# A change to a kernel

A Trainium2 kernel in raw Bass. Each change is traced through the code before it is run; then its result is given, and at the end why.

## The inputs

From the reference program:

~~~python
kernel_name = 'mk_audio_tower_d2_tok_audfeat512_r4_273de5'
~~~

The reference program's inputs, by name, type and shape:

~~~text
x: float32 [32, 250, 64]
L0_tok_W0: float32 [128, 256]
L0_tok_b0: float32 [128]
L0_tok_W1: float32 [128, 512]
L0_tok_b1: float32 [128]
L0_tok_W2: float32 [128, 1024]
L0_tok_b2: float32 [128]
L0_tok_pos: float32 [1, 250, 128]
L0_attn_A_real: float32 [64]
L0_attn_A_imag: float32 [64]
L0_attn_B_mat: float32 [64, 128]
L0_attn_C_mat: float32 [128, 64]
L0_attn_D_vec: float32 [128]
L0_ffn_Wg: float32 [128, 16]
L0_ffn_bg: float32 [16]
L0_ffn_We: float32 [16, 128, 128]
L0_ffn_be: float32 [16, 128]
L1_attn_Wq: float32 [128, 128]
L1_attn_bq: float32 [128]
L1_attn_Wk: float32 [128, 128]
L1_attn_bk: float32 [128]
L1_attn_Wv: float32 [128, 128]
L1_attn_bv: float32 [128]
L1_attn_Wa: float32 [128, 128]
L1_attn_ba: float32 [128]
L1_ffn_switch_w: float32 [16, 128]
L1_ffn_switch_b: float32 [16]
L1_ffn_expert_w: float32 [16, 128, 128]
L1_ffn_expert_b: float32 [16, 128]
~~~

## The kernel

This version passes the check below. Parts that the changes do not touch are left out, as marked.

~~~python
from contextlib import ExitStack
import concourse.bass as bass
from concourse import mybir
ALU = mybir.AluOpType
ACT = mybir.ActivationFunctionType
AX_X = mybir.AxisListType.X
F32 = mybir.dt.float32
BF16 = mybir.dt.bfloat16
I32 = mybir.dt.int32
P = 128
B = 32
S_IN = 250
D_IN = 64
PATCH = 16
L = S_IN - PATCH + 1
BU = 2
W = BU * L
U = B // BU
NTOK = B * L
TAPS = PATCH // 2
XT = S_IN - 1
N_STATE = 64
E = 16
LN_EPS = 1e-5
ATTN_EPS = 1e-6
TILE = 128
TPB = 2
LP = TPB * TILE
NT = BU * TPB
CAP = int(1.2 * NTOK / E)
EM = CAP // P
# ... lines 32 to 35 left out
NSLOT = FILLS * FILL * P
HEAD = U * NT * P - NTOK
ROW = P + 3
RES_BUFS = 4
NOWHERE = 1.0e6
DT = 0.01
DAMP_MIN = 0.0005
LN_EXP = "natural_log_exp_and_others"
# ... lines 44 to 50 stand in the diff
    [(f"level{s}", 32) for s in LEVELS] + [("first_wins", NT * E), ("expert_id", E), ("slot_of", NT), ("token", NT)]
C_OFF = {}
# ... lines 53 to 56 left out
def kernel_body(nc, ins, slots, out):
    ctx = ExitStack()
    with ctx:
        def sb(name, shape, dt=F32):
            return ctx.enter_context(nc.sbuf_tensor(name, shape, dt))
# ... lines 62 to 66 left out
        def const(name):
            a, b = C_OFF[name]
            return cst[:, a:b]
# ... lines 70 to 76 left out
        cols = sb("cols", [P, 16])
# ... lines 78 to 88 left out
        rstd = sb("rstd", [P, W])
# ... lines 90 to 99 left out
        be0 = sb("be0", [E, P])
        gs = sb("gs", [B, 8 * E])
        gT = sb("gT", [E, B])
# ... lines 103 to 106 left out
        wsel = [sb(f"wsel{i}", [P, BU, P]) for i in range(2)]
        ffn = sb("ffn", [P, W])
        wqkav = sb("wqkav", [P, 4, P])
        bv = sb("bv", [P, P])
        u3 = [sb(f"u3{i}", [P, BU, LP]) for i in range(2)]
# ... lines 112 to 115 left out
        qs = [sb(f"qs{i}", [P, BU * LP]) for i in range(2)]
        prod = {n: sb(f"prod{n}", [P, BU * LP // n]) for n in (2, 4, 8, 16, 32, 64)}
        near = sb("near", [P, NT, 32])
# ... lines 119 to 140 stand in the diff
        plain = [sb(f"plain{i}", [P, NT, P]) for i in range(2)]
        empty = sb("empty", [P, FILL, ROW])
# ... lines 143 to 157 left out
        bk = [p[:, i, :] for p in pair for i in range(2)]
        near_ps, far_ps = pair[1], pair[2]
        names = """
# ... lines 161 to 164 left out
            gate_pe gate_dve gate_act pick_ready wsel0 wsel1
            ffn_y ffn_done h2 h2T h2_ready stats3 agg3 log3 rstd3 u3_normed u3T u3_ready
# ... lines 167 to 175 stand in the diff
        names += [f"done{i}" for i in range(RES_BUFS)]
        s = {n: sem(n) for n in names}
        def units(eng, body, depth):
            for u in range(U + depth):
                body(u, u % 2)
        def live(u, k=0):
            return not isinstance(u, int) or 0 <= u - k < U
        def need(eng, name, value):
            if not isinstance(value, int) or value > 0:
                eng.wait_ge(s[name], value)
        def dma_slot(eng, name, u, par):
            each = 16 * (NT if name == "sent" else 2)
            eng.wait_ge(s[f"{name}{par}"], u // 2 * each if isinstance(u, int) else (u - par) * (each // 2))
        def seg(t, u):
            return t[:, bass.ds(u * W + (HEAD if t is h else 0), W)]
        def by_token(u):
            return h[:, bass.ds(u * (NT * P), NT * P)].rearrange("p (m f) -> p m f", m=NT)
        def two(ap):
            return ap.rearrange("p (b t) -> p b t", b=BU)
# ... lines 195 to 202 left out
        def _(sp):
# ... lines 204 to 261 left out
            for par in range(2):
                sp.wait_ge(s[f"sent{par}"], 16 * NT * U // 2)
                sp.wait_ge(s[f"plain_out{par}"], 32 * U // 2)
            sp.wait_ge(s["pads_ready"], PADS)
            for e in range(E):
                sp.dma_start(rows[e], slots[e * CAP:e * CAP + EM * P, :].rearrange("(p m) c -> p m c", m=EM))\
                  .then_inc(s[f"rows_in{e}"], 16)
                if e % 2:
                    for half in range(2):
                        first = (e - 1 + half) * CAP + EM * P
# ... lines 272 to 274 left out
        def _(pool):
            pool.memset(empty[:, :, :], 0.0).then_inc(s["empty_ready"], 1)
            pool.wait_ge(s["empty_ready"], 1)
            pool.memset(empty[:, :, ROW - 1:ROW].bitcast(I32), int(NOWHERE)).then_inc(s["empty_ready"], 1)
            for t in q + k:
                pool.memset(t[:, :, L:LP], 0.0).then_inc(s["pads_ready"], 1)
            for t in a:
                pool.memset(t[:, :, L:LP], 1.0).then_inc(s["pads_ready"], 1)
# ... lines 283 to 285 left out
            pool.memset(cand[:, :, E:E + 1], 0.5).then_inc(s["pads_ready"], 1)
            pool.memset(attn[:, :, :, :], 0.0).then_inc(s["pads_ready"], 1)
            pool.memset(rests[:, :, 0:ROW - 1], 0.0).then_inc(s["pads_ready"], 1)
            pool.memset(rests[:, :, ROW - 1:ROW].bitcast(I32), int(NOWHERE)).then_inc(s["pads_ready"], 1)
            for t in rest_ut:
                pool.memset(t[:, :, :], 0.0).then_inc(s["pads_ready"], 1)
            for t in rest_res:
# ... lines 293 to 307 stand in the diff
            def scatter(e):
                need(pool, "res_ready", e + 1)
                for m in range(EM):
                    pool.indirect_dma_start(
                        out=out, out_offset=bass.IndirectOffsetOnAxis(ap=rows[e][:, m, P + 2:P + 3].bitcast(I32), axis=0),
# ... lines 313 to 320 left out
            for par in range(2):
                pool.wait_ge(s[f"plain_out{par}"], 32 * U // 2)
# ... lines 323 to 332 left out
        def _(pe):
# ... lines 334 to 339 left out
            def conv(u, par, a, b):
                for j in range(a, b):
                    mm = pe.matmul(psH[par][:, 0:W], wconv[:, j, :], xin[par][:, :, 2 * j:2 * j + L],
# ... lines 343 to 345 left out
            def body(u, par):
# ... lines 347 to 365 left out
                if live(v):
                    need(pe, "sq1", v + 1)
                    need(pe, "std1", v)
                    pe.matmul(psV[:, 0:W], const("mean"), sq[:, :], start=True, stop=True).then_inc(s["var1"], 1)
                if live(u):
                    conv(u, par, 4, 6)
                if live(y):
                    need(pe, "sq2_ready", y + 1)
                    need(pe, "std2_ready", y)
                    pe.matmul(psV2[:, 0:W], const("mean"), sq2[:, :], start=True, stop=True).then_inc(s["var2"], 1)
                if live(u):
                    conv(u, par, 6, 7)
                if live(v):
                    need(pe, "u1_ready", v + 1)
                    need(pe, "vin_ready", v)
                    pe.matmul(psB[:, 0:W], ssm_in[:, :], u1[:, :], start=True, stop=True).then_inc(s["bu"], 1)
# ... lines 382 to 388 left out
            pe.wait_ge(s["msum_ready"], U)
            pe.wait_ge(s["h0"], U)
            pe.wait_ge(s["vin_ready"], U)
            pe.wait_ge(s["h1"], U)
            pe.matmul(gps[0:B, 0:E], msum[:, :], wg[:, :], start=True, stop=True).then_inc(s["gate_pe"], 1)
            pe.wait_ge(s["gate_dve"], 2)
            pe.matmul(bk[1][0:E, 0:B], gs[:, 3 * E:4 * E], const("ident")[0:B, 0:B], start=True, stop=True)
            pe.matmul(bk[2][0:1, 0:B], pick_f[:, :], const("ident")[0:B, 0:B], start=True, stop=True)\
# ... lines 397 to 403 stand in the diff
            def near_level(n, b, kk, qq):
                for m in range(TPB):
                    for g in range(4):
                        at = b * LP + m * TILE + 32 * g
                        mm = pe.matmul(near_at(n, b)[32 * g:32 * g + 32, m * 32:m * 32 + 32],
                                       kk[:, at:at + 32], qq[:, at:at + 32], start=True, stop=True)
                return mm
            def far_level(b, kk, qq, size):
                for m in range(b * TPB, b * TPB + TPB):
                    for at in range(0, TILE, 2 * size):
                        c = m * TILE + at
                        mm = pe.matmul(far_ps[at:at + size, 0, c + size:c + 2 * size], kk[:, c:c + size],
                                       qq[:, c + size:c + 2 * size], start=True, stop=True)
                return mm
            def turned(dst, src, m):
                b, second = m // TPB, m % TPB
                n = L - TILE if second else TILE
                c = b * L + second * TILE
                return pe.transpose(dst[0:n, m * P:(m + 1) * P], src[:, c:c + n], const("ident"))
            def body(u, par):
# ... lines 424 to 430 stand in the diff
                    need(pe, "grown", v_ * LV + n)
                    for b in range(BU):
                        if size < 32:
# ... lines 434 to 449 stand in the diff
                    need(pe, "cross_placed", y + 1)
                    need(pe, "v_ready", y + 1)
                    for b in range(BU):
                        pe.matmul(far_ps[:, b, 0:P + 1], attn[:, b, 0, :], v[yp][:, b * TPB, :], start=True, stop=True)
                        pe.matmul(far_ps[:, b, P + 1:2 * P + 2], attn[:, b, 1, :], v[yp][:, b * TPB, :],
                                  start=True, stop=False)
                        mm = pe.matmul(far_ps[:, b, P + 1:2 * P + 2], attn[:, b, 2, :], v[yp][:, b * TPB + 1, :],
                                       start=False, stop=True)
# ... lines 458 to 533 stand in the diff
                    pe.matmul(bk[7][:, 96:96 + NT * E], upper_bf[:, :], oh[:, 0:NT * E], start=True, stop=False,
                              skip_group_check=True)
                    for d in range(1, NT + 1):
# ... lines 537 to 542 stand in the diff
            pe.wait_ge(s["grown"], U * LV)
            for c in range(4):
# ... lines 545 to 551 stand in the diff
                pe.wait_ge(s[f"rows_in{e}"], 16)
                need(pe, "ut_ready", e - 1)
                for m in range(EM):
                    mm = pe.transpose(bk[4 + e % 2][:, m * P:(m + 1) * P], rows[e][:, m, 0:P], const("ident"))
                mm.then_inc(s["rowsT"], 1)
            def expert(e):
                need(pe, "ut_ready", e + 1)
                need(pe, "res_part", e - 1)
                for m in range(EM):
                    mm = pe.matmul(bk[6 + e % 2][:, m * P:(m + 1) * P], ut[e % 2][:, m, :], wexp_c[:, e, :],
                                   start=True, stop=True)
                mm.then_inc(s["expert_y"], 1)
            def turn_rest(t):
                pe.wait_ge(s[f"rest_in{t}"], 32)
                need(pe, "rest_ut_ready", t - 1)
                pe.transpose(bk[t % 2][:, 0:P], rests[:, t, 0:P], const("ident")).then_inc(s["restT"], 1)
            def expert_rest(t):
                need(pe, "rest_ut_ready", t + 1)
                need(pe, "rest_part", t - 1)
                for half in range(2):
                    mm = pe.matmul(bk[2 + t % 2][:, 0:P], rest_ut[t % 2][:, half, :], wexp_c[:, 2 * t + half, :],
                                   start=(half == 0), stop=(half == 1))
                mm.then_inc(s["rest_y"], 1)
# ... lines 575 to 584 left out
        def _(act):
            def body(u, par):
# ... lines 587 to 602 left out
                if live(y):
# ... lines 604 to 608 left out
                    act.activation(rstd2[:, :], std2[:, :], ACT.Exp, scale=-0.5).then_inc(s["rstd2_ready"], 1)
            act.preload_act_table_set("sqrt_and_others")
            act.dma_start(xin[0][:, :, :], ins["x2"][:, 0:BU, :]).then_inc(s["x0"], 16)
            act.dma_start(cols[:, :], ins["cols"]).then_inc(s["cols_in"], 16)
# ... lines 613 to 620 left out
            act.activation(gs[:, 2 * E:3 * E], gs[:, E:2 * E], ACT.Exp).then_inc(s["gate_act"], 1)
            act.wait_ge(s["gate_dve"], 4)
            act.wait_ge(s["pads_ready"], PADS)
            def rstd_of(n, stage, t):
                need(act, f"agg{stage}", n + 1)
                act.activation(t["log"][:, :], t["agg"][:, :, 1], ACT.Ln, bias=eps[:, :]).then_inc(s[f"log{stage}"], 1)
                need(act, f"log{stage}", n + 1)
                act.activation(t["rstd"][:, :], t["log"][:, :], ACT.Exp, scale=-0.5).then_inc(s[f"rstd{stage}"], 1)
            def body(u, par):
                w, v_, y = u - 1, u - 2, u - 3
                wp, yp = 1 - par, 1 - par
                if live(u):
                    need(act, "ffn_y", u + 1)
                    need(act, "h2", u)
                    for b in range(BU):
                        at = bass.ds(u * BU + b, 1)
# ... lines 637 to 645 stand in the diff
                if live(u):
                    need(act, "h2T", u + 1)
                    ht = by_token(u).rearrange("p (b t) f -> p b t f", b=BU)
# ... lines 649 to 669 stand in the diff
                    for g in range(4):
# ... lines 671 to 685 stand in the diff
                        act.copy(attn[lo:lo + n, :, 0:3:2, lo + n:lo + 2 * n],
                                 far_ps[lo:lo + n, 0, :].rearrange("p (b t c) -> p b t c", b=BU, t=TPB)
                                 [:, :, :, lo + n:lo + 2 * n]).then_inc(s["far_placed"], 1)
                    need(act, "lv128", v_ + 1)
                    act.copy(attn[:, :, 1, :], far_ps[:, 1, 0:BU * P].rearrange("p (b c) -> p b c", b=BU))\
                       .then_inc(s["cross_placed"], 1)
                if live(u):
                    need(act, "u3T", u + 1)
                    act.copy(u3[par][:, :, :].rearrange("p b t -> p (b t)"), bk[6]).then_inc(s["u3_ready"], 1)
                if live(y):
# ... lines 696 to 698 left out
                    for m in range(NT):
                        pl = act.activation(plain[yp][:, m, :], pay[yp][:, m, 0:P], ACT.Identity,
                                            scale=r0["gain"][:, m:m + 1], bias=r0["lift"][:, m:m + 1])
                    pl.then_inc(s["plain_ready"], 1)
            units(act, body, 4)
            for c in range(4):
                need(act, "wexp_mm", c + 1)
                act.copy(wexp_c[:, 4 * c:4 * c + 4, :].rearrange("p e f -> p (e f)"), bk[c]).then_inc(s["wexp_ready"], 1)
            def turn_rows(e):
                need(act, "rowsT", e + 1)
                need(act, "expert_y", e - 1)
                act.copy(ut[e % 2][:, :, :].rearrange("p m r -> p (m r)"), bk[4 + e % 2]).then_inc(s["ut_ready"], 1)
# ... lines 711 to 722 left out
        def _(dve):
# ... lines 724 to 730 left out
            def then(ins):
                steps[0] += 1
                ins.then_inc(s["dve_setup"], 1)
                dve.wait_ge(s["dve_setup"], steps[0])
# ... lines 735 to 850 left out
            dve.wait_ge(s["gate_pe"], 1)
            then(stt(g(0), bk[0][0:B, 0:E], 1.0 / L, gate_b[:, :], ALU.mult, ALU.add))
            then(dve.tensor_reduce(g1(0), g(0), AX_X, ALU.max))
            ts(g(1), g(0), g1(0), None, ALU.subtract).then_inc(s["gate_dve"], 1)
# ... lines 855 to 862 left out
            then(tt(g(5), g(4), const("expert_id")[0:B, :], ALU.mult))
            dve.tensor_reduce(pick_f[:, :], g(5), AX_X, ALU.add).then_inc(s["gate_dve"], 1)
            dve.wait_ge(s["gate_pe"], 2)
            dve.tensor_copy(pick[:, :], bk[2][0:1, 0:B]).then_inc(s["pick_ready"], 1)
# ... lines 867 to 876 stand in the diff
                x = ap.rearrange("p (n two c) -> p n two c", two=2, c=size)
                return x[:, :, 0, :], x[:, :, 1, :]
            def route(ap):
                return ap.rearrange("p (m o) -> p m o", o=1).to_broadcast([P, NT, E])
            def per_expert(ap):
                return ap.rearrange("p (o e) -> p o e", o=1).to_broadcast([P, NT, E])
            def body(u, par):
                w, v_, y, z = u - 1, u - 2, u - 3, u - 4
                wp, vp, yp, zp = 1 - par, par, 1 - par, par
                kf = k[vp][:, :, :].rearrange("p b t -> p (b t)")
                af = a[vp][:, :, :].rearrange("p b t -> p (b t)")
                def level(n, size):
                    if not live(v_):
                        return
                    nb = near[:, :, :].rearrange("p (b m) c -> p b m c", b=BU)
                    need(dve, f"lv{size}", v_ * 2 + 2)
                    if size == 1:
                        need(dve, "near_placed", v_ * 4)
                        m = const("diag32").rearrange("p (x o c) -> p x o c", x=1, o=1).to_broadcast([P, BU, TPB, 32])
                        tt(nb, near_both(0), m, ALU.mult)\
                            .then_inc(s["diag_ready"], 1)
                    else:
                        need(dve, "grown", v_ * LV + n)
                    block = af if size == 1 else prod[size][:, :]
                    tl, tr = halves(block, 1)
                    ql, qr = halves(qs[vp][:, :], size)
                    kl, kr = halves(kf, size)
                    if size < 64:
                        tt(prod[2 * size][:, :], tl[:, :, 0], tr[:, :, 0], ALU.mult)
                    else:
                        qr, tl = qr[:, 1::2], tl[:, 1::2]
                        kl, tr = kl[:, 0::2], tr[:, 0::2]
                    shape = [P, BU * LP // size // 2 if size < 64 else BU, size]
                    tt(qr, qr, tl.to_broadcast(shape), ALU.mult)
                    if size == 1:
                        need(dve, "diag_ready", v_ + 1)
                    last = tt(kl, kl, tr.to_broadcast(shape), ALU.mult)
                    if size < 32:
                        m = const(f"level{size}").bitcast(I32).rearrange("p (o c) -> p o c", o=1)
                        m = m.rearrange("p (x o) c -> p x o c", x=1).to_broadcast([P, BU, TPB, 32])
                        last = dve.copy_predicated(nb, m, near_both(n + 1))
                    last.then_inc(s["grown"], 1)
                def stats(name, n, t, src):
                    for m in range(NT):
                        st = dve.bn_stats(t["stats"][:, m, :], src[:, m, :])
                    st.then_inc(s[f"stats{name}"], 1)
                def aggregate(name, t):
# ... lines 924 to 953 stand in the diff
                        dma_slot(dve, "sent", y, yp)
                    old = by_token(y)
                    for m in range(NT):
                        b, t = m // TPB, m % TPB
# ... lines 958 to 1038 stand in the diff
                    need(dve, "a_ready", w + 1)
                    if live(y):
                        need(dve, "lv128", y + 1)
# ... lines 1042 to 1068 stand in the diff
                need(dve, "expert_y", e + 1)
                if e >= RES_BUFS:
# ... lines 1071 to 1096 left out
def kernel(**inputs):
# ... lines 1098 to 1108 left out
    cols = [col(i["L0_tok_b0"]), col(i["L0_tok_b1"]), col(i["L0_tok_b2"]),
            col(np.concatenate([i["L0_attn_A_real"]] * 2)), col(np.concatenate([i["L0_attn_A_imag"]] * 2)),
            col(i["L0_attn_D_vec"]), col(i["L1_attn_bq"]), col(i["L1_attn_bk"]), col(i["L1_attn_ba"])]
    cols = np.concatenate(cols + [z] * (16 - len(cols)), axis=1)
# ... lines 1113 to 1119 left out
        "wswitch": np.ascontiguousarray(i["L1_ffn_switch_w"].T), "bswitch": np.tile(i["L1_ffn_switch_b"], (P, 1)),
# ... lines 1121 to 1126 left out
    args, sent = {}, {}
    for name, a in arrays.items():
        sent[f"in_{name}"] = a
        args[name] = nc.dram_tensor(f"in_{name}", a.shape, _mybir.dt.from_np(a.dtype), kind="ExternalInput").ap()
    slots = nc.dram_tensor("slots", (NSLOT, ROW), F32, kind="Internal").ap()
# ... lines 1132 to 1148 left out
        "token": p[:, None] + tile // TPB * L + tile % TPB * TILE,
# ... lines 1150 to 1154 left out
~~~

## The check

Each version is built for the chip and then run in the instruction-level simulator with its race detector on. The run must end, and the outputs must be finite and agree with the reference within bounds. A version can fail by a data race, a semaphore race, a deadlock, NaN or inf, wrong values, a read of memory that it has not written, or a refusal by the build. The simulator fills memory that was never written with NaN and refuses most reads of bytes that still belong to an earlier tile.

## Change 1, to the kernel above

~~~diff
--- before.py
+++ after.py
@@ -44,7 +44,7 @@
 SIGMOID = "sigmoid_and_others"
 WB_IN = 16 * 9
 PADS = 2 * 4 + 9
-R_STEPS = 11
+R_STEPS = 10
 LV = 7
 LEVELS = [1, 2, 4, 8, 16]
 CONSTS = [("ident", P), ("center", P), ("mean", P), ("ones", P), ("upper", P), ("diag32", 32)] + \
@@ -119,22 +119,21 @@
         attn = sb("attn", [P, BU, 3, P])
         den = sb("den", [P, BU, TPB])
         rden = sb("rden", [P, BU, TPB])
-        u4 = sb("u4", [P, NT * P])
+        h3f = sb("h3f", [P, NT * P])
         h2f = sb("h2f", [P, W])
         u3t = sb("u3t", [P, NT, P])
-        u4t = sb("u4t", [P, NT, P])
         ln = [{n: sb(f"ln{i}_{n}", [P, NT] + w)
                for n, w in (("stats", [6]), ("agg", [2]), ("log", []), ("rstd", []), ("shift", []))}
               for i in (3, 4)]
         wswitch = sb("wswitch", [P, E])
+        wswitch_c = sb("wswitch_c", [P, E])
         bswitch = sb("bswitch", [P, E])
         upper_bf = sb("upper_bf", [P, P], BF16)
         ones_bf = sb("ones_bf", [P, P], BF16)
-        r1 = {n: sb(f"r_{n}", [P, NT, E]) for n in "logit shifted exps first rank ranked".split()}
+        r1 = {n: sb(f"r_{n}", [P, NT, E]) for n in "raw logit shifted exps rank ranked".split()}
         cand = sb("cand", [P, NT, E + 1])
-        turn_dve = sb("turn_dve", [1, 2])
         onehot = sb("onehot", [P, NT, E], BF16)
-        r0 = {n: sb(f"r0_{n}", [P, NT]) for n in "top best total prob rank base over slotf tok scale gain lift".split()}
+        r0 = {n: sb(f"r0_{n}", [P, NT]) for n in "top best total rank base over slotf gain lift".split()}
         slot = [sb(f"slot{i}", [P, NT], I32) for i in range(2)]
         seen = sb("seen", [P, E])
         pay = [sb(f"pay{i}", [P, NT, ROW]) for i in range(2)]
@@ -167,9 +166,9 @@
             q_mm k_mm a_mm v_mm q_ready k_ready a_ready v_ready
             qs_ready lv1 lv2 lv4 lv8 lv16 lv32 lv64 lv128 diag_ready grown near_placed far_placed cross_placed
             av den_ready rden_ready h3
-            stats4 agg4 log4 rstd4 shift4 u4_normed u4T u4_ready logits
-            r_dve r_shifted exps_ready onehot_ready prob_ready ranks ranks_read ranked marked slot_parts
-            slot_ready plain_ready plain_out0 plain_out1 sent0 sent1
+            stats4 agg4 log4 rstd4 shift3 h3T h3T_ready logits
+            r_dve exps_ready onehot_ready base_ready prob_ready ranks ranks_read ranked rank_ready tok_ready
+            slot_parts slot_ready plain_ready plain_out0 plain_out1 sent0 sent1
             wexp_mm wexp_ready rowsT ut_ready expert_y res_part res_ready
             restT rest_ut_ready rest_y rest_part rest_ready rest_done0 rest_done1""".split()
         names += [f"rows_in{e}" for e in range(E)] + [f"rest_in{t}" for t in range(E // 2)]
@@ -293,15 +292,30 @@
                 pool.memset(t[:, :], 0.0).then_inc(s["pads_ready"], 1)
             pool.wait_ge(s["pads_ready"], PADS)
             def body(u, par):
-                y = u - 4
-                yp = par
-                if live(y):
-                    need(pool, "slot_ready", y + 1)
+                z = u - 4
+                zp = par
+                if live(z):
+                    need(pool, "h3", z + 1)
+                    pool.tensor_scalar(pay[zp][:, :, P + 2].bitcast(I32), const("token"), float(z * W), None, ALU.add)\
+                        .then_inc(s["tok_ready"], 1)
+                    need(pool, "rank_ready", z + 1)
+                    need(pool, "base_ready", z + 1)
+                    pool.tensor_scalar(r0["over"][:, :], r0["rank"][:, :], float(CAP), NOWHERE, ALU.is_gt, ALU.mult)
+                    pool.tensor_tensor(r0["slotf"][:, :], r0["rank"][:, :], r0["base"][:, :], ALU.add)\
+                        .then_inc(s["slot_parts"], 1)
+                    need(pool, "slot_parts", z + 1)
+                    if live(z, 2):
+                        dma_slot(pool, "sent", z, zp)
+                    pool.scalar_tensor_tensor(slot[zp][:, :], r0["over"][:, :], 1.0, r0["slotf"][:, :], ALU.mult, ALU.add)\
+                        .then_inc(s["slot_ready"], 1)
+                    need(pool, "slot_ready", z + 1)
+                    need(pool, "tok_ready", z + 1)
+                    need(pool, "prob_ready", z + 1)
                     for m in range(NT):
                         pool.indirect_dma_start(
-                            out=slots, out_offset=bass.IndirectOffsetOnAxis(ap=slot[yp][:, m:m + 1], axis=0),
-                            in_=pay[yp][:, m, :], in_offset=None, bounds_check=last_slot, oob_is_err=False)\
-                            .then_inc(s[f"sent{yp}"], 16)
+                            out=slots, out_offset=bass.IndirectOffsetOnAxis(ap=slot[zp][:, m:m + 1], axis=0),
+                            in_=pay[zp][:, m, :], in_offset=None, bounds_check=last_slot, oob_is_err=False)\
+                            .then_inc(s[f"sent{zp}"], 16)
             pool.wait_ge(s["prefilled"], 16 * FILLS)
             last_slot = pool.to_reg(E * CAP - 1)
             units(pool, body, 4)
@@ -397,7 +411,8 @@
               .then_inc(s["gate_pe"], 1)
             pe.wait_ge(s["gate_dve"], 3)
             pe.matmul(bk[3][:, 0:B], const("ones")[0:E, :], gT[:, :], start=True, stop=True)
-            pe.matmul(bk[4][:, 0:B], be0[:, :], gT[:, :], start=True, stop=True).then_inc(s["gate_pe"], 1)
+            pe.matmul(bk[4][:, 0:B], be0[:, :], gT[:, :], start=True, stop=True)
+            pe.matmul(bk[5][:, 0:E], const("center"), wswitch[:, :], start=True, stop=True).then_inc(s["gate_pe"], 1)
             pe.wait_ge(s["gate_dve"], 4)
             pe.wait_ge(s["pads_ready"], PADS)
             pe.wait_ge(s["route_bf"], 2)
@@ -424,7 +439,6 @@
                 w, v_, y = u - 1, u - 2, u - 3
                 wp, vp, yp = 1 - par, par, 1 - par
                 kf = k[vp][:, :, :].rearrange("p b t -> p (b t)")
-                qf = q[vp][:, :, :].rearrange("p b t -> p (b t)")
                 def level(n, size):
                     if not live(v_):
                         return
@@ -434,16 +448,9 @@
                             near_level(n + 1, b, kf, qs[vp]).then_inc(s[f"lv{size}"], 1)
                         else:
                             far_level(b, kf, qs[vp], size).then_inc(s[f"lv{size}"], 1)
-                def projection(i, name):
-                    pe.matmul(two(bk[i % 2][:, 0:W]), wqkav[:, i, :], u3[wp][:, :, 0:L], start=True, stop=True)\
+                def projection(i, bank, name):
+                    pe.matmul(two(bk[bank][:, 0:W]), wqkav[:, i, :], u3[wp][:, :, 0:L], start=True, stop=True)\
                       .then_inc(s[name], 1)
-                if live(v_):
-                    need(pe, "qs_ready", v_ + 1)
-                    need(pe, "k_ready", v_ + 1)
-                    need(pe, "q_ready", v_ + 1)
-                    for b in range(BU):
-                        near_level(0, b, kf, qf)
-                        near_level(1, b, kf, qs[vp]).then_inc(s["lv1"], 1)
                 if live(y):
                     need(pe, "near_placed", y * 4 + 4)
                     need(pe, "far_placed", y * 3 + 3)
@@ -458,76 +465,74 @@
                     mm.then_inc(s["av"], 1)
                 level(1, 2)
                 if live(u):
-                    if isinstance(u, int):
-                        pe.wait_ge(s[f"wsel{par}"], 32 * (u // 2 + 1))
-                    else:
-                        pe.wait_ge(s[f"wsel{par}"], (u - par) * 16 + 32)
-                    need(pe, "a_ready", w)
+                    pe.wait_ge(s[f"wsel{par}"], 32 * (u // 2 + 1))
+                    need(pe, "v_ready", w)
                     for b in range(BU):
                         mm = pe.matmul(bk[0][:, b * L:(b + 1) * L], wsel[par][:, b, :],
                                        u2[:, bass.ds(u * W + b * L, L)], start=True, stop=True)
                     mm.then_inc(s["ffn_y"], 1)
-                if live(w):
-                    if live(u):
-                        need(pe, "ffn_done", u + 1)
-                    else:
-                        need(pe, "a_ready", w)
-                    need(pe, "u3_ready", w + 1)
-                    projection(0, "q_mm")
+                if live(y):
+                    need(pe, "h3", y + 1)
+                    need(pe, "u3_ready", min(u, U))
+                    for m in range(NT):
+                        mm = pe.transpose(bk[6][:, m * P:(m + 1) * P], pay[yp][:, m, 0:P], const("ident"))
+                    mm.then_inc(s["h3T"], 1)
                 level(2, 4)
                 if live(w):
-                    need(pe, "q_ready", w + 1)
-                    projection(2, "a_mm")
+                    need(pe, "u3_ready", w + 1)
+                    need(pe, "k_ready", w)
+                    projection(0, 1, "q_mm")
+                if live(y):
+                    need(pe, "h3T_ready", y + 1)
+                    need(pe, "ranks_read", y)
+                    for m in range(NT):
+                        mm = pe.matmul(bk[7][:, m * E:(m + 1) * E], h3f[:, m * P:(m + 1) * P], wswitch_c[:, :],
+                                       start=True, stop=True)
+                    mm.then_inc(s["logits"], 1)
+                level(3, 8)
                 if live(u):
                     need(pe, "h2", u + 1)
                     need(pe, "u3_ready", u)
                     for m in range(NT):
                         mm = turned(bk[6], h2f, m)
                     mm.then_inc(s["h2T"], 1)
-                level(3, 8)
                 if live(w):
-                    need(pe, "v_ready", w)
-                    projection(1, "k_mm")
-                if live(y):
-                    need(pe, "u4_normed", y + 1)
                     if live(u):
-                        need(pe, "h2_ready", u + 1)
-                    for m in range(NT):
-                        mm = pe.transpose(bk[6][:, m * P:(m + 1) * P], u4t[:, m, :], const("ident"))
-                    mm.then_inc(s["u4T"], 1)
+                        need(pe, "ffn_done", u + 1)
+                    else:
+                        need(pe, "v_ready", w)
+                    projection(2, 0, "a_mm")
                 level(4, 16)
-                if live(y):
-                    need(pe, "u4_ready", y + 1)
-                    need(pe, "ranks_read", y)
-                    for m in range(NT):
-                        mm = pe.matmul(bk[7][:, m * E:(m + 1) * E], u4[:, m * P:(m + 1) * P], wswitch[:, :],
-                                       start=True, stop=True)
-                    mm.then_inc(s["logits"], 1)
+                if live(w):
+                    need(pe, "q_ready", w + 1)
+                    projection(1, 1, "k_mm")
                 if live(v_):
                     need(pe, "far_placed", v_ * 3)
                     need(pe, "h3", v_)
                 level(5, 32)
+                level(6, 64)
                 if live(w):
+                    need(pe, "qs_ready", w + 1)
                     need(pe, "k_ready", w + 1)
-                    for m in range(NT):
-                        mm = pe.matmul(bk[1][:, m * P:(m + 1) * P],
-                                       u3[wp][:, m // TPB, (m % TPB) * TILE:(m % TPB + 1) * TILE], wqkav[:, 3, :],
-                                       start=True, stop=True)
-                    mm.then_inc(s["v_mm"], 1)
-                level(6, 64)
+                    need(pe, "q_ready", w + 1)
+                    kw = k[wp][:, :, :].rearrange("p b t -> p (b t)")
+                    qw = q[wp][:, :, :].rearrange("p b t -> p (b t)")
+                    for b in range(BU):
+                        near_level(0, b, kw, qw)
+                        near_level(1, b, kw, qs[wp]).then_inc(s["lv1"], 1)
                 if live(v_):
                     need(pe, "grown", v_ * LV + 7)
                     for b in range(BU):
                         mm = pe.matmul(far_ps[:, 1, b * P:(b + 1) * P], kf[:, b * LP:b * LP + TILE],
                                        qs[vp][:, b * LP + TILE:(b + 1) * LP], start=True, stop=True)
                     mm.then_inc(s["lv128"], 1)
-                if live(u):
-                    need(pe, "u3_normed", u + 1)
-                    if live(y):
-                        need(pe, "u4_ready", y + 1)
+                if live(w):
+                    need(pe, "a_ready", w + 1)
                     for m in range(NT):
-                        mm = pe.transpose(bk[6][:, m * P:(m + 1) * P], u3t[:, m, :], const("ident"))
-                    mm.then_inc(s["u3T"], 1)
+                        mm = pe.matmul(bk[0][:, m * P:(m + 1) * P],
+                                       u3[wp][:, m // TPB, (m % TPB) * TILE:(m % TPB + 1) * TILE], wqkav[:, 3, :],
+                                       start=True, stop=True)
+                    mm.then_inc(s["v_mm"], 1)
                 if live(y):
                     need(pe, "onehot_ready", y + 1)
                     oh = onehot[:, :, :].rearrange("p m e -> p (m e)")
@@ -537,6 +542,11 @@
                         mm = pe.matmul(bk[7][:, 96 + d * E:96 + (NT + 1) * E], ones_bf[:, :], oh[:, 0:(NT + 1 - d) * E],
                                        start=False, stop=(d == NT), skip_group_check=True)
                     mm.then_inc(s["ranks"], 1)
+                if live(u):
+                    need(pe, "u3_normed", u + 1)
+                    for m in range(NT):
+                        mm = pe.transpose(bk[6][:, m * P:(m + 1) * P], u3t[:, m, :], const("ident"))
+                    mm.then_inc(s["u3T"], 1)
             units(pe, body, 4)
             pe.wait_ge(s["a_ready"], U)
             pe.wait_ge(s["v_ready"], U)
@@ -545,7 +555,7 @@
                 pe.matmul(bk[c], const("center"), wexp[:, 4 * c:4 * c + 4, :].rearrange("p e f -> p (e f)"),
                           start=True, stop=True).then_inc(s["wexp_mm"], 1)
             pe.wait_ge(s["h3"], U)
-            pe.wait_ge(s["u4_ready"], U)
+            pe.wait_ge(s["h3T_ready"], U)
             pe.wait_ge(s["ranks_read"], U)
             pe.wait_ge(s["wexp_ready"], 4)
             def turn_rows(e):
@@ -637,9 +647,12 @@
                         f = act.activation(ffn[:, b * L:(b + 1) * L], bk[0][:, b * L:(b + 1) * L], ACT.Identity,
                                            bias=gbias[:, at], scale=gate[:, at])
                     f.then_inc(s["ffn_done"], 1)
+                if live(y):
+                    need(act, "h3T", y + 1)
+                    act.copy(h3f[:, :], bk[6]).then_inc(s["h3T_ready"], 1)
                 if live(w):
                     need(act, "q_mm", w + 1)
-                    act.activation(q[wp][:, :, 0:L], two(bk[0][:, 0:W]), ACT.Relu, bias=cols[:, 6:7])\
+                    act.activation(q[wp][:, :, 0:L], two(bk[1][:, 0:W]), ACT.Relu, bias=cols[:, 6:7])\
                        .then_inc(s["q_ready"], 1)
                 if live(y):
                     rstd_of(y, 4, ln[1])
@@ -649,21 +662,21 @@
                     hp = bk[6].rearrange("p (b t f) -> p b t f", b=BU, t=TPB)
                     act.copy(ht[:, :, 0, :], hp[:, :, 0, :])
                     act.copy(ht[0:L - TILE, :, 1, :], hp[0:L - TILE, :, 1, :]).then_inc(s["h2_ready"], 1)
-                if live(y):
-                    need(act, "shift4", y + 1)
-                    for m in range(NT):
-                        nm = act.activation(u4t[:, m, :], pay[yp][:, m, 0:P], ACT.Identity,
-                                            scale=ln[1]["rstd"][:, m:m + 1], bias=ln[1]["shift"][:, m:m + 1])
-                    nm.then_inc(s["u4_normed"], 1)
+                act.preload_act_table_set(SIGMOID)
+                if live(w):
+                    need(act, "a_mm", w + 1)
+                    act.activation(a[wp][:, :, 0:L], two(bk[0][:, 0:W]), ACT.Sigmoid, bias=cols[:, 8:9])\
+                       .then_inc(s["a_ready"], 1)
+                act.preload_act_table_set(LN_EXP)
                 if live(w):
                     need(act, "k_mm", w + 1)
                     act.activation(k[wp][:, :, 0:L], two(bk[1][:, 0:W]), ACT.Relu, bias=cols[:, 7:8])\
                        .then_inc(s["k_ready"], 1)
-                if live(y):
-                    need(act, "u4T", y + 1)
-                    act.copy(u4[:, :], bk[6]).then_inc(s["u4_ready"], 1)
                 if live(u):
                     rstd_of(u, 3, ln[0])
+                if live(y):
+                    need(act, "r_dve", y * R_STEPS + 4)
+                    act.activation(r1["exps"][:, :, :], r1["shifted"][:, :, :], ACT.Exp).then_inc(s["exps_ready"], 1)
                 if live(v_):
                     need(act, "av", v_)
                     need(act, "grown", v_ * LV + 5)
@@ -671,15 +684,13 @@
                         act.copy(attn[32 * g:32 * g + 32, :, 0:3:2, 32 * g:32 * g + 32],
                                  near[32 * g:32 * g + 32, :, :].rearrange("p (b t) c -> p b t c", b=BU))\
                            .then_inc(s["near_placed"], 1)
-                act.preload_act_table_set(SIGMOID)
-                if live(w):
-                    need(act, "a_mm", w + 1)
-                    act.activation(a[wp][:, :, 0:L], two(bk[0][:, 0:W]), ACT.Sigmoid, bias=cols[:, 8:9])\
-                       .then_inc(s["a_ready"], 1)
-                act.preload_act_table_set(LN_EXP)
-                if live(y):
-                    need(act, "r_shifted", y + 1)
-                    act.activation(r1["exps"][:, :, :], r1["shifted"][:, :, :], ACT.Exp).then_inc(s["exps_ready"], 1)
+                if live(u):
+                    need(act, "shift3", u + 1)
+                    need(act, "u3T", u)
+                    for m in range(NT):
+                        nm = act.activation(u3t[:, m, :], by_token(u)[:, m, :], ACT.Identity,
+                                            scale=ln[0]["rstd"][:, m:m + 1], bias=ln[0]["shift"][:, m:m + 1])
+                    nm.then_inc(s["u3_normed"], 1)
                 if live(v_):
                     need(act, "lv64", v_ * 2 + 2)
                     for lo, n in ((0, 32), (64, 32), (0, 64)):
@@ -867,10 +878,9 @@
             dve.tensor_copy(gT[:, :], bk[1][0:E, 0:B]).then_inc(s["gate_dve"], 1)
             dve.wait_ge(s["gate_pe"], 3)
             then(dve.tensor_copy(gate[:, :], bk[3][:, 0:B]))
+            dve.tensor_copy(wswitch_c[:, :], bk[5][:, 0:E])
             dve.tensor_copy(gbias[:, :], bk[4][:, 0:B]).then_inc(s["gate_dve"], 1)
             then(dve.memset(seen[:, :], 0.0))
-            then(dve.memset(turn_dve[:, :], 0.0))
-            then(dve.tensor_copy(r0["tok"][:, :], const("token")))
             dve.wait_ge(s["gate_dve"], 4)
             dve.wait_ge(s["pads_ready"], PADS)
             def halves(ap, size):
@@ -924,30 +934,33 @@
                     for m in range(NT):
                         ag = dve.bn_aggr(t["agg"][:, m, :], t["stats"][:, m, :])
                     ag.then_inc(s[f"agg{name}"], 1)
-                def normalise(t, dst, src):
-                    for m in range(NT):
-                        nm = ts(dst[:, m, :], src[:, m, :], t["agg"][:, m, 0:1], t["rstd"][:, m:m + 1],
-                                ALU.subtract, ALU.mult)
-                    return nm
-                def shift(name, n, t):
-                    need(dve, f"rstd{name}", n + 1)
-                    need(dve, f"agg{name}", n + 1)
-                    stt(t["shift"][:, :], t["agg"][:, :, 0], -1.0, t["rstd"][:, :], ALU.mult, ALU.mult)\
-                        .then_inc(s[f"shift{name}"], 1)
                 r = r1
                 def step(ins):
                     ins.then_inc(s["r_dve"], 1)
                 def after(unit, count):
                     need(dve, "r_dve", unit * R_STEPS + count)
                 level(0, 1)
+                if live(z):
+                    need(dve, "ranks", z + 1)
+                    need(dve, "ranks_read", z)
+                    need(dve, "rank_ready", z)
+                    rk = bk[7][:, 96:96 + (NT + 1) * E].rearrange("p (m e) -> p m e", e=E)
+                    step(tt(r["rank"][:, :, :], rk[:, 0:NT, :], per_expert(seen[:, :]), ALU.add))
                 if live(y):
                     need(dve, "av", y + 1)
                     pd = far_ps[:, :, 0:TPB * (P + 1)].rearrange("p b (t f) -> p b t f", t=TPB)
                     ts(den[:, :, :], pd[:, :, :, P], ATTN_EPS, None, ALU.add).then_inc(s["den_ready"], 1)
+                if live(z):
+                    after(z, 10)
+                    tt(seen[:, :], rk[:, NT, :], seen[:, :], ALU.add).then_inc(s["ranks_read"], 1)
+                    tt(r["ranked"][:, :, :], r["rank"][:, :, :], onehot[:, :, :], ALU.mult).then_inc(s["ranked"], 1)
                 if live(y):
                     need(dve, "den_ready", y + 1)
                     dve.reciprocal(rden[:, :, :], den[:, :, :]).then_inc(s["rden_ready"], 1)
-                level(1, 2)
+                if live(z):
+                    need(dve, "ranked", z + 1)
+                    need(dve, "slot_ready", z)
+                    dve.tensor_reduce(r0["rank"][:, :], r["ranked"][:, :, :], AX_X, ALU.add).then_inc(s["rank_ready"], 1)
                 if live(y):
                     need(dve, "rden_ready", y + 1)
                     if live(y, 2):
@@ -958,81 +971,52 @@
                         mx = stt(pay[yp][:, m, 0:P], pd[:, b, t, 0:P], rden[:, b, t:t + 1], old[:, m, :],
                                  ALU.mult, ALU.add)
                     mx.then_inc(s["h3"], 1)
+                level(1, 2)
+                if live(y):
+                    need(dve, "h3", y + 1)
+                    stats(4, y, ln[1], pay[yp][:, :, 0:P])
+                level(2, 4)
                 if live(u):
                     need(dve, "ffn_done", u + 1)
                     need(dve, "h2T", u)
                     tt(h2f[:, :], seg(h, u), ffn[:, :], ALU.add).then_inc(s["h2"], 1)
                 if live(y):
-                    need(dve, "h3", y + 1)
-                    stats(4, y, ln[1], pay[yp][:, :, 0:P])
                     need(dve, "stats4", y + 1)
-                    tt(turn_dve[:, 0:1], turn_dve[:, 1:2], turn_dve[:, 1:2], ALU.add)
                     aggregate(4, ln[1])
-                if live(z):
-                    need(dve, "ranks", z + 1)
-                    need(dve, "ranks_read", z)
-                    rk = bk[7][:, 96:96 + (NT + 1) * E].rearrange("p (m e) -> p m e", e=E)
-                    step(tt(r["rank"][:, :, :], rk[:, 0:NT, :], per_expert(seen[:, :]), ALU.add))
-                level(2, 4)
-                if live(y):
-                    shift(4, y, ln[1])
-                if live(z):
-                    after(z, 10)
-                    tt(seen[:, :], rk[:, NT, :], seen[:, :], ALU.add).then_inc(s["ranks_read"], 1)
-                    tt(r["ranked"][:, :, :], r["rank"][:, :, :], onehot[:, :, :], ALU.mult).then_inc(s["ranked"], 1)
-                if live(z):
-                    need(dve, "ranked", z + 1)
-                    step(dve.tensor_reduce(r0["rank"][:, :], r["ranked"][:, :, :], AX_X, ALU.add))
-                    need(dve, "prob_ready", z + 1)
-                    dve.tensor_copy(pay[zp][:, :, P], r0["scale"][:, :])
-                    dve.tensor_copy(pay[zp][:, :, P + 1], r0["prob"][:, :])
-                    dve.tensor_copy(pay[zp][:, :, P + 2].bitcast(I32), r0["tok"][:, :]).then_inc(s["marked"], 1)
                 level(3, 8)
-                if live(z):
-                    after(z, 11)
-                    ts(r0["over"][:, :], r0["rank"][:, :], float(CAP), NOWHERE, ALU.is_gt, ALU.mult)
-                    tt(r0["slotf"][:, :], r0["rank"][:, :], r0["base"][:, :], ALU.add).then_inc(s["slot_parts"], 1)
-                    need(dve, "marked", z + 1)
-                    ts(r0["tok"][:, :], r0["tok"][:, :], float(W), None, ALU.add)
+                if live(y):
+                    need(dve, "logits", y + 1)
+                    need(dve, "rstd4", y + 1)
+                    step(tt(r["raw"][:, :, :], bk[7][:, 0:NT * E].rearrange("p (m e) -> p m e", m=NT),
+                            route(ln[1]["rstd"][:, :]), ALU.mult))
                 if live(u):
                     need(dve, "h2_ready", u + 1)
                     stats(3, u, ln[0], by_token(u))
-                if live(z):
-                    need(dve, "slot_parts", z + 1)
-                    if live(z, 2):
-                        dma_slot(dve, "sent", z, zp)
-                    tt(slot[zp][:, :], r0["slotf"][:, :], r0["over"][:, :], ALU.add).then_inc(s["slot_ready"], 1)
+                if live(y):
+                    after(y, 1)
+                    step(tt(r["logit"][:, :, :], r["raw"][:, :, :], per_expert(bswitch[:, :]), ALU.add))
+                level(4, 16)
+                if live(y):
+                    after(y, 2)
+                    step(dve.tensor_reduce(r0["top"][:, :], r["logit"][:, :, :], AX_X, ALU.max))
                 if live(u):
                     need(dve, "stats3", u + 1)
-                    tt(turn_dve[:, 0:1], turn_dve[:, 1:2], turn_dve[:, 1:2], ALU.add)
                     aggregate(3, ln[0])
-                level(4, 16)
+                if live(y):
+                    after(y, 3)
+                    need(dve, "exps_ready", y)
+                    step(tt(r["shifted"][:, :, :], r["logit"][:, :, :], route(r0["top"][:, :]), ALU.subtract))
+                    after(y, 4)
+                    step(stt(cand[:, :, 0:E], r["shifted"][:, :, :], 0.0,
+                             const("first_wins").rearrange("p (m e) -> p m e", e=E), ALU.is_equal, ALU.mult))
+                level(5, 32)
                 if live(u):
                     need(dve, "rstd3", u + 1)
                     need(dve, "agg3", u + 1)
-                    need(dve, "u3T", u)
-                    normalise(ln[0], u3t, by_token(u)).then_inc(s["u3_normed"], 1)
-                if live(y):
-                    need(dve, "logits", y + 1)
-                    step(tt(r["logit"][:, :, :], bk[7][:, 0:NT * E].rearrange("p (m e) -> p m e", m=NT),
-                            per_expert(bswitch[:, :]), ALU.add))
-                if live(y):
-                    after(y, 1)
-                    step(dve.tensor_reduce(r0["top"][:, :], r["logit"][:, :, :], AX_X, ALU.max))
-                level(5, 32)
-                if live(y):
-                    after(y, 2)
-                    need(dve, "exps_ready", y)
-                    tt(r["shifted"][:, :, :], r["logit"][:, :, :], route(r0["top"][:, :]), ALU.subtract)\
-                        .then_inc(s["r_shifted"], 1)
-                    step(tt(r["first"][:, :, :], r["logit"][:, :, :], route(r0["top"][:, :]), ALU.is_equal))
-                if live(y):
-                    after(y, 3)
-                    step(tt(cand[:, :, 0:E], r["first"][:, :, :],
-                            const("first_wins").rearrange("p (m e) -> p m e", e=E), ALU.mult))
-                level(6, 64)
-                if live(y):
-                    after(y, 4)
+                    stt(ln[0]["shift"][:, :], ln[0]["agg"][:, :, 0], -1.0, ln[0]["rstd"][:, :], ALU.mult, ALU.mult)\
+                        .then_inc(s["shift3"], 1)
+                if live(y):
+                    after(y, 5)
                     step(dve.tensor_reduce(r0["best"][:, :], cand[:, :, :], AX_X, ALU.max))
                 if live(w):
                     need(dve, "q_ready", w + 1)
@@ -1042,27 +1026,31 @@
                     tt(qs[wp][:, :], q[wp][:, :, :].rearrange("p b t -> p (b t)"),
                        a[wp][:, :, :].rearrange("p b t -> p (b t)"), ALU.mult).then_inc(s["qs_ready"], 1)
                 if live(y):
-                    after(y, 5)
+                    after(y, 6)
                     need(dve, "ranks", y)
                     tt(onehot[:, :, :], cand[:, :, 0:E], route(r0["best"][:, :]), ALU.is_equal)\
                         .then_inc(s["onehot_ready"], 1)
-                    step(stt(r0["base"][:, :], r0["best"][:, :], -float(CAP), const("slot_of"), ALU.mult, ALU.add))
+                    need(dve, "slot_parts", y)
+                    stt(r0["base"][:, :], r0["best"][:, :], -float(CAP), const("slot_of"), ALU.mult, ALU.add)\
+                        .then_inc(s["base_ready"], 1)
+                level(6, 64)
+                if live(y):
+                    need(dve, "exps_ready", y + 1)
+                    step(dve.tensor_reduce(r0["total"][:, :], r["exps"][:, :, :], AX_X, ALU.add))
                 if live(w):
                     need(dve, "v_mm", w + 1)
-                    tt(v[wp][:, :, 0:P], bk[1][:, :].rearrange("p (m f) -> p m f", m=NT),
+                    tt(v[wp][:, :, 0:P], bk[0][:, :].rearrange("p (m f) -> p m f", m=NT),
                        bv[:, :].rearrange("p (o f) -> p o f", o=1).to_broadcast([P, NT, P]), ALU.add)\
                         .then_inc(s["v_ready"], 1)
                 if live(y):
-                    need(dve, "exps_ready", y + 1)
-                    step(dve.tensor_reduce(r0["total"][:, :], r["exps"][:, :, :], AX_X, ALU.add))
                     after(y, 7)
+                    step(dve.reciprocal(pay[yp][:, :, P + 1], r0["total"][:, :]))
+                    after(y, 8)
+                    step(tt(pay[yp][:, :, P], ln[1]["rstd"][:, :], pay[yp][:, :, P + 1], ALU.mult))
+                    after(y, 9)
                     need(dve, "plain_ready", y)
-                    step(dve.reciprocal(r0["prob"][:, :], r0["total"][:, :]))
-                    after(y, 8)
-                    step(tt(r0["scale"][:, :], ln[1]["rstd"][:, :], r0["prob"][:, :], ALU.mult))
-                    tt(r0["lift"][:, :], ln[1]["shift"][:, :], r0["prob"][:, :], ALU.mult)
-                    after(y, 9)
-                    ts(r0["gain"][:, :], r0["scale"][:, :], 1.0, None, ALU.add).then_inc(s["prob_ready"], 1)
+                    stt(r0["lift"][:, :], ln[1]["agg"][:, :, 0], -1.0, pay[yp][:, :, P], ALU.mult, ALU.mult)
+                    ts(r0["gain"][:, :], pay[yp][:, :, P], 1.0, None, ALU.add).then_inc(s["prob_ready"], 1)
             units(dve, body, 4)
             def finish(e):
                 buf = res[e % RES_BUFS]
~~~

### Trace

1. Hunks, in order.
- R_STEPS goes 11 to 10.
- Buffers: u4, u4t, turn_dve, `first`, `prob`, `tok`, `scale` leave; h3f, wswitch_c, `raw` enter.
- Semaphores: six leave (shift4, u4_normed, u4T, u4_ready, r_shifted, marked) and six enter (shift3, h3T, h3T_ready, base_ready, rank_ready, tok_ready).
- Pool: token, `over`, `slotf` and `slot` are now computed there, then the scatter.
- PE setup: `center` times wswitch into bk[5].
- PE body: lv1 moves one iteration earlier, q and k use bk[1], a and v use bk[0], and h3T, h2T, u3T share bk[6].
- PE tail: waits h3T_ready.
- ACT: h3f copy, earlier sigmoid, and u3_normed moves here.
- DVE setup: wswitch_c copy; tok removed.
- DVE body: rank, routing and payload steps reordered.

2. R_STEPS. Steps for y are raw 1, logit 2, top 3, shifted 4, cand 5, best 6, total 7, reciprocal 8, scale 9. `rank` is 10, run at the head of the next iteration. Unit 0 ends at 10 before unit 1's raw gives 11. `after(z, 10)` and ACT's `y * R_STEPS + 4` fit.

3. Algebra. The logits were ((h - mean)·rstd)·W + b. They are now rstd·(h·(center·W)) + b, with `raw` multiplied by the per-token rstd. `center` is used as lhsT, and a centring matrix is symmetric. `lift` = -mean·scale equals the old shift·prob, and gain = scale + 1 is kept. Columns P and P+1 still hold scale and prob. The token becomes `const("token") + z*W`, 470 per unit as before. `shifted == 0.0` replaces `logit == top`. The values agree up to rounding.

4. Setup. DVE reads bk[5] after `gate_pe` 3, whose increment is on the bk[5] matmul itself. PE passes `gate_dve` 4, which comes after the copy, before touching the far banks. The wait for the load of `wswitch` is in lines left out; nothing printed contradicts it.

5. bk[0]. Order: ffn(u), a(w), v(w). ffn waits `v_ready` w, which says v of w-1 was read. a waits `ffn_done` u+1, or `v_ready` w once u = U. v waits `a_ready` w+1. Every reader is covered.

6. bk[1]. q waits `k_ready` w, and k waits `q_ready` w+1. The final k read is covered by the lv1 wait `k_ready` w+1, before wexp_mm uses the bank.

7. bk[6]. Can h3T land while ACT copies u3 of the previous unit? At u=3 it waits u3_ready 3, so units 0 to 2 are copied; at u=U+2 it waits U. h2T follows logits, which waited h3T_ready. u3T waits u3_normed, which descends from shift3, stats3 and h2_ready, so ACT has read h2T. The tail waits h3T_ready U. The chain holds.

8. bk[7]. Logits wait ranks_read y, reached at the DVE head of the same iteration. Ranks wait onehot_ready, downstream of raw, so the DVE read is finished. The bits cleared by the ranks' start=True no longer matter to logits already completed.

9. Near banks. lv1(w) is now written during iteration u, while DVE works on v_. DVE's last near PSUM read is level(4,16), which gives grown v_*7+5. PE's level(5,32) waits exactly that before lv1, so neither a bank conflict nor an overwrite is possible. At u=1, v_ is dead and nobody reads. The next DVE level(0,1) waits lv1 v_*2+2, and PE's next near write waits grown v_*7+1.

10. Far banks. Level 5 waits `far_placed` v_*3 and `h3` v_; levels 6 and 128 follow on the same queue. ACT reads bank 4 after lv64 while lv128 writes bank 5. These are different banks.

11. q, k, a, qs, v. At u, unit w reuses the buffers of y. k and a are rewritten after k_mm and a_mm, behind PE's level waits on unit v_, hence after DVE's work on y. qs[wp] waits `lv128` y+1. v[wp] waits v_mm, issued after av(y). PE matmuls complete in program order, as the Trainium skill's TensorE page says, so v_mm's increment covers av.

12. pay. New readers are PE's h3T and Pool's token column. For h3 of y+2: DVE waited `logits` of y, beyond h3T; `plain_ready`, asked at y+1, covers ACT; `dma_slot` covers the scatter, which itself follows tok_ready. Pool's token write waits `h3` z+1, so it follows that same drain. Columns P and P+1 are disjoint from what plain reads (0:P). Could transposing pay spread NaN from pad rows? Before, u4t was affine in the same rows, so transposing pay brings in no new NaN.

13. h3f. ACT's rewrite waits h3T y+1, behind the previous logits on PE. u3t's rewrite waits u3T u. ln[0]["shift"] is rewritten after rstd3 of the next unit, which ACT issues after u3_normed.

14. Pool chain. `over` and `slotf` wait rank_ready and base_ready; `slot_parts` is waited before the sum. Each core takes its share in order on its own partitions, so the later increment covers `over`. slot[zp] for z=2 waits sent0 at 64 = 16·4. DVE rewrites rank after slot_ready z, and base after slot_parts y, which at y=1 is 1 and was made by unit 0. The DMAs wait slot_ready, tok_ready and prob_ready; steps 8 and 9 precede prob_ready. All operands are SBUF, so Pool's lack of PSUM access is no obstacle. Is Pool's scalar_tensor_tensor with an int32 output accepted? The Trainium skill does not say; this stays a residual risk. Conversion of fp32 to int32 on output was already used on DVE.

15. Deadlock, a middle trip. PE: av, lv2, ffn, h3T (h3 comes before DVE's level 1), lv4, q, logits (h3T_ready; ACT needs only ffn and h3T), lv8, h2T (h2 after level 2), a, lv16, k, lv32, lv64, lv1 (qs needs a and q), lv128 (grown 7), v, ranks, u3T.
DVE's raw needs rstd4, which ACT gives before h2_ready from agg4, issued earlier. ACT: ffn, h3f, q, rstd4, h2, a, k, rstd3 (agg3 follows lv16), exps (step 4 follows agg3), near, u3_normed (shift3 needs rstd3, already given), far, cross, u3, plain.
DVE's base waits Pool's slot_parts for z, which needs this iteration's rank_ready and the previous base_ready. There is no cycle. At u=0 the zero waits are skipped. At u=U+3 only z remains: rank, Pool, done.

16. DVE hazards. turn_dve is gone, but stats to aggregate still has explicit waits on stats3 and stats4. lift reads agg behind the rstd4 wait and P behind step 9. exps is overwritten only after step 4 of the next unit, past total's step 7.

17. Weighing. Every traced reuse closes. The riskiest new access is lv1 of w entering the near banks during v_'s levels, closed by level(5,32)'s wait on `grown`. What remains is Pool's acceptance of the new instruction and the unseen load wait for wswitch. The forecast is a pass.

Verdict before the run: it passes the check (chance of passing: 80 in 100).

### Result

The version was refused by the build.

~~~text
ValueError: I-690: Engine Pool is invalid for TensorScalarPtr instruction. Must be DVE. A scalar_tensor_tensor runs only on the Vector engine (DVE), and the compiler refuses the program. Use nc.vector.scalar_tensor_tensor
  line 273, in kernel_body: @block.gpsimd
  line 321, in _: units(pool, body, 4)
  line 179, in units: body(u, u % 2)
  line 309, in body: pool.scalar_tensor_tensor(slot[zp][:, :], r0["over"][:, :], 1.0, r0["slotf"][:, :], ALU.mult, ALU.add)\
~~~

## Trying a fix

Step 14 raised this doubt; the message settles it. Error I-690 refuses `pool.scalar_tensor_tensor`, at its line 309, because Pool is invalid for TensorScalarPtr; the int32 output is not blamed. Multiplying `over` by 1.0 adds nothing, so a Pool `tensor_tensor` add supplies the same slot. Every other printed `stt` is DVE's.

~~~diff
--- before.py
+++ after.py
@@ -307,5 +307,5 @@
                     if live(z, 2):
                         dma_slot(pool, "sent", z, zp)
-                    pool.scalar_tensor_tensor(slot[zp][:, :], r0["over"][:, :], 1.0, r0["slotf"][:, :], ALU.mult, ALU.add)\
+                    pool.tensor_tensor(slot[zp][:, :], r0["slotf"][:, :], r0["over"][:, :], ALU.add)\
                         .then_inc(s["slot_ready"], 1)
                     need(pool, "slot_ready", z + 1)
~~~

The call just before, for `slotf`, is already a Pool `tensor_tensor` and the build went past it. The sum is unchanged, and the wait on `slot_parts` and the increment of `slot_ready` stay. The new risk is the int32 output from two fp32 inputs on Pool. The refusal also hid everything later in the build and the whole run, including the reordered PE, ACT and DVE bodies. The traced waits make a pass likelier than not. Chance of passing: 80 in 100.

The patched version was refused by the build.

~~~text
AssertionError: tensor_tensor on nc.gpsimd: an integer add needs in0, in1 and out of one dtype, got dt.float32, dt.float32 and dt.int32 (neuron-cc: NCC_EBIR028 "Integer TensorTensor operation add requires matching dtypes for all operands"); convert first, or use nc.vector.tensor_tensor
  line 273, in kernel_body: @block.gpsimd
  line 321, in _: units(pool, body, 4)
  line 179, in units: body(u, u % 2)
  line 309, in body: pool.tensor_tensor(slot[zp][:, :], r0["slotf"][:, :], r0["over"][:, :], ALU.add)\
~~~

### A second try, on top of the first

The first try cured the first fault: I-690 is gone. Its patch fell short, because its `tensor_tensor` is itself refused. The message counts a sum stored as int32 as an integer add, whose operands must share one dtype; `slotf` and `over` are float32 and `slot` is int32. Pool's token `tensor_scalar`, float32 into int32, built. A repair can take a float32 sum and then a conversion. Adding `over` into `slotf` in place and storing `slot` through `tensor_scalar` with 0.0 keeps the work on Pool. The conversion reads what the sum wrote, so the sum needs its own increment: `slot_parts` now rises by two per unit, and DVE's wait before rewriting `base` becomes `2 * y`. The message's other remedy, the Vector engine, would undo the move.

~~~diff
--- before.py
+++ after.py
@@ -304,8 +304,11 @@
                     pool.tensor_tensor(r0["slotf"][:, :], r0["rank"][:, :], r0["base"][:, :], ALU.add)\
                         .then_inc(s["slot_parts"], 1)
-                    need(pool, "slot_parts", z + 1)
+                    need(pool, "slot_parts", 2 * z + 1)
+                    pool.tensor_tensor(r0["slotf"][:, :], r0["slotf"][:, :], r0["over"][:, :], ALU.add)\
+                        .then_inc(s["slot_parts"], 1)
+                    need(pool, "slot_parts", 2 * z + 2)
                     if live(z, 2):
                         dma_slot(pool, "sent", z, zp)
-                    pool.tensor_tensor(slot[zp][:, :], r0["slotf"][:, :], r0["over"][:, :], ALU.add)\
+                    pool.tensor_scalar(slot[zp][:, :], r0["slotf"][:, :], 0.0, None, ALU.add)\
                         .then_inc(s["slot_ready"], 1)
                     need(pool, "slot_ready", z + 1)
@@ -1031,5 +1034,5 @@
                     tt(onehot[:, :, :], cand[:, :, 0:E], route(r0["best"][:, :]), ALU.is_equal)\
                         .then_inc(s["onehot_ready"], 1)
-                    need(dve, "slot_parts", y)
+                    need(dve, "slot_parts", 2 * y)
                     stt(r0["base"][:, :], r0["best"][:, :], -float(CAP), const("slot_of"), ALU.mult, ALU.add)\
                         .then_inc(s["base_ready"], 1)
~~~

Both new calls have forms that the build already took: a float32 Pool `tensor_tensor` and a `tensor_scalar` into int32. Values stay below 2^24, so the sum is exact. For unit y, Pool's next increment waits for `base_ready`, which DVE gives after its own wait on `2 * y`, so the doubled count brings no cycle. The remaining risk is all that has not yet run: the reordered banks and buffers, and any wait in a left-out line. Chance of passing: 79 in 100.

The patched version passed the check.

The run confirms that Pool takes the float32 sum and the separate conversion, and that the rest of the change passes with them; the patched version was not run on a chip. The patch cures the fault for the check and undoes none of the change. It gives up the single-instruction sum for one more Pool instruction and wait. The doubled counts of `slot_parts` were not tested apart from the conversion. The order that the second try names, Pool's next increment after `base_ready`, keeps an increment that the wait on `2 * y` did not count behind that wait. It is not what rules out a cycle: the two increments of the unit before wait for that unit's `h3`, `rank_ready` and `base_ready`, which the Vector engine gives before it reaches the wait.

## Why change 1 failed

One rule of the build refused the change, and a second refused the first repair; both come from its messages. A `scalar_tensor_tensor` belongs to the Vector engine alone. A Pool `tensor_tensor` add with an integer output needs one dtype throughout. Before the change, the Vector engine's `tt(slot[zp][:, :], r0["slotf"][:, :], r0["over"][:, :], ALU.add)` kept clear of both.

On a chip. The build refuses this version, so no program exists and nothing reaches a chip.

The trace in hindsight. Step 14 met the line and asked the right question: "Is Pool's scalar_tensor_tensor with an int32 output accepted?" It carried the point as a residual risk, and step 17 then forecast a pass. The printed code offered a warning: every other `stt` stands in the Vector block, and this was the only such fused form newly given to Pool.

The question joined two matters. The first message objects to the engine; the int32 output came up in the second, over an add of the same two float32 operands. Step 14's comfort that fp32 to int32 conversion "was already used on DVE" therefore supported nothing on Pool, where the answer depends on the instruction: `tensor_scalar` makes that conversion in the patched version, and `tensor_tensor` was refused it.

Step 12 lists Pool's token column among the new readers of `pay`. Pool writes that column, as the step itself goes on to say, and the refusal does not turn on it. The ordering work does not touch this fault, and the patched version keeps those lines except around `slot_parts`, which now rises twice per unit and has one more wait on Pool.

To carry over. When a change moves arithmetic to another engine, check each instruction form, and its operand dtypes, against what that engine accepts: on Pool, `scalar_tensor_tensor` is refused, and so is a `tensor_tensor` add of float32 into int32, while a float32 `tensor_tensor` and a `tensor_scalar` into int32 built in the patched version.
